# A change to a kernel

A Trainium2 kernel in raw Bass. Each change is traced through the code before it is run; then its result is given, and at the end why.

## The inputs

From the reference program:

~~~python
kernel_name = 'mk_xattn_ffn_d1_seqx_r4_0d354f'
~~~

The reference program's inputs, by name, type and shape:

~~~text
x: float32 [4, 512, 256]
ctx_1024: float32 [4, 512, 256]
mask_Bx1x1xS2_ff0: float32 [4, 1, 1, 512]
L0_xattn_W_Q: float32 [16, 256, 64]
L0_xattn_W_K: float32 [16, 256, 64]
L0_xattn_W_V: float32 [16, 256, 64]
L0_xattn_W_O: float32 [16, 64, 256]
L0_xattn_b_Q: float32 [16, 64]
L0_xattn_b_K: float32 [16, 64]
L0_xattn_b_V: float32 [16, 64]
L0_xattn_b_O: float32 [256]
L0_ffn_shared_w1: float32 [512, 256]
L0_ffn_shared_w2: float32 [256, 512]
L0_ffn_expert_w1: float32 [8, 512, 256]
L0_ffn_expert_w2: float32 [8, 256, 512]
L0_ffn_router_w: float32 [8, 256]
L0_ffn_ln_gamma: float32 [256]
L0_ffn_ln_beta: float32 [256]
~~~

## The kernel

This version passes the check below. Parts that the changes do not touch are left out, as marked.

~~~python
from contextlib import ExitStack
import concourse.bass as bass
from concourse import mybir
F32 = mybir.dt.float32
F32R = mybir.dt.float32r
U32 = mybir.dt.uint32
I32 = mybir.dt.int32
ALU = mybir.AluOpType
ACT = mybir.ActivationFunctionType
AX = mybir.AxisListType
P = 128
B, S, D = 4, 512, 256
T = B * S
NT = T // P
KT = D // P
H, DH = 16, 64
HP = H // 2
QT = S // P
F = 512
FT = F // P
NE = 8
EPS = 1e-5
# ... lines 23 to 28 left out
S_ALL = P * QT * (QT + 1) // 2
T_UNITS = [[0], [1, 3], [2]]
T_W = [S - P * j for j in range(QT)]
T_OFF = {0: 0, 1: T_W[0], 3: T_W[0] + T_W[1], 2: T_W[0] + T_W[1] + T_W[3]}
def wait_alone(eng, s, value, passed):
    eng.wait_ge(s, value)
    eng.sem_inc(passed, 1)
def attention(nc, ap, zt):
    with ExitStack() as ctx:
        def sb(name, shape, dt=F32):
            return ctx.enter_context(nc.sbuf_tensor(name, shape, dt))
# ... lines 40 to 44 left out
def attention_seen_keys(nc, x, ctx_t, mask, wkqv, bkq_d, ident_d, zt, xh, xl, lowest, future):
    ctx = ExitStack()
    with ctx:
        def sb(name, shape, dt=F32):
            return ctx.enter_context(nc.sbuf_tensor(name, shape, dt))
        def sem(name):
            return ctx.enter_context(nc.semaphore(name))
# ... lines 52 to 54 left out
        ident = sb("ident", [P, P])
# ... lines 56 to 60 left out
        stats = sb("stats", [P, 2, QT, 6])
        mv = sb("mv", [P, 2, QT, 2])
        var_eps = sb("var_eps", [P, 2, QT])
        neg_half = sb("neg_half", [P, QT])
        rstd = sb("rstd", [P, 2, QT])
# ... lines 66 to 72 left out
        NSB = 4
        sc = sb("sc", [P, NSB, S_ALL])
        mx = sb("mx", [P, NSB, QT])
# ... lines 76 to 83 left out
        pps = ctx.enter_context(nc.psum_tensor("pps", [P, 2, 512], F32))
        SB_ = [(0, 0), (0, P), (1, 0), (2, 0)]
# ... lines 86 to 89 left out
        s_zero, s_gp, s_tab, passed = sem("s_zero"), sem("s_gp"), sem("s_tab"), sem("passed")
# ... lines 91 to 98 left out
        C = {s_wkq: 16, s_wv: 16, s_skq: 3, s_sv: 2, s_proj: 3 * B, s_hi: 4 * B, s_lo: 4 * B,
# ... lines 100 to 102 left out
        def at(turn, s, k):
            return turn * C[s] + (C[s] + k)
# ... lines 105 to 108 left out
        def split(index, last=False):
# ... lines 110 to 112 left out
        def projected(index, last=False):
# ... lines 114 to 124 left out
        def schedule(eng, step):
            for k in range(-5, 0):
                step(0, k, False)
            with eng.Fori(0, HP - 1) as hp:
                for k in range(NH):
                    step(hp, k, False)
            for k in range(NH):
                step(HP - 1, k, True)
# ... lines 133 to 152 left out
            def turn(hp, last):
                if not last:
                    sp.wait_ge(s_skq, at(hp, s_skq, C[s_skq]))
                    sp.dma_start(wraw[:, 0:2], wkqv[hp + 1, :, 0:2]).then_inc(s_wkq, 16)
                    sp.wait_ge(s_sv, at(hp, s_sv, C[s_sv]))
                    sp.dma_start(wraw[:, 2], wkqv[hp + 1, :, 2]).then_inc(s_wv, 16)
                for u in range(B):
                    sp.wait_ge(s_za, at(hp, s_za, 2 * u + 2))
                    sp.dma_start(zt[hp, :, u * S:(u + 1) * S], zz[:, u % 2]).then_inc(s_zo[u % 2], 16)
# ... lines 162 to 167 left out
        def _(pool):
# ... lines 169 to 179 left out
            def power(b):
                pool.wait_ge(s_ve, b + 1)
                pool.tensor_tensor(rstd[:, b % 2], var_eps[:, b % 2], neg_half[:], ALU.pow).then_inc(s_rstd, 1)
# ... lines 183 to 216 left out
            def step(turn, k, last_turn):
                if head(k + 2, last_turn):
                    n = k + 2
                    wait_alone(pool, s_rc, at(turn, s_rc, n + 1), passed)
                    for i in range(QT):
                        e = sc[:, n % NSB, S_OFF[i]:S_OFF[i] + S_W[i]]
                        pool.tensor_tensor(e, e, rc[:, n % NSB, i:i + 1].to_broadcast([P, S_W[i]]), ALU.mult).then_inc(s_nrm, 1)
                if not last_turn:
                    if k == 1:
                        split_kq(turn, 1)
                    if k == 4:
                        split_v(turn, 1)
            schedule(pool, step)
        @block.tensor
        def _(pe):
# ... lines 232 to 243 left out
            def project(turn, which, u, last_turn, between=None):
# ... lines 245 to 270 left out
            def scores(turn, n):
# ... lines 272 to 274 left out
                for i in range(QT):
                    bank, col = SB_[i]
# ... lines 277 to 286 left out
            def turn_probs(turn, n, units):
                if 0 in units:
                    pe.wait_ge(s_nrm, at(turn, s_nrm, 4 * n + 4))
                for m in units:
                    tiles = T_UNITS[m]
# ... lines 292 to 311 left out
            def step(turn, k, last_turn):
# ... lines 313 to 330 left out
        def _(act):
# ... lines 332 to 347 left out
            def high(turn, which, u, last_turn):
                n = unit(which, u)
                act.wait_ge(s_proj, at(turn, s_proj, projected(n, last_turn)))
                src = pps[:, n % 2, :]
# ... lines 352 to 354 left out
                elif which == Q_:
                    for s in range(2):
                        rows = slice(s * DH, (s + 1) * DH)
# ... lines 358 to 376 left out
            def z_copy(turn, n):
                u, s = n // 2, n % 2
                rows = slice(s * DH, (s + 1) * DH)
# ... lines 380 to 383 left out
            def step(turn, k, last_turn):
                if k >= 0:
                    probs_high(turn, k)
                if head(k + 2, last_turn):
                    exps(turn, k + 2)
                for which, u in step_projections(k, last_turn):
                    high(turn, which, u, last_turn)
                if k >= 0:
                    z_copy(turn, k)
            schedule(act, step)
        @block.vector
        def _(dve):
# ... lines 396 to 435 left out
            def low(turn, which, u, last_turn):
                n = unit(which, u)
                src = pps[:, n % 2, :]
# ... lines 439 to 442 left out
                elif which == Q_:
                    for s in range(2):
                        rows = slice(s * DH, (s + 1) * DH)
# ... lines 446 to 459 left out
            def masked_max(turn, n):
# ... lines 461 to 463 left out
                for i in range(QT):
                    bank, col = SB_[i]
# ... lines 466 to 470 left out
            def negate_max(turn, n):
# ... lines 472 to 475 left out
                dve.tensor_tensor(lowest[:, u], lowest[:, u], mx[:, n % NSB, :], ALU.min).then_inc(s_low, 1)
            def reciprocal(turn, n):
                dve.wait_ge(s_exp, at(turn, s_exp, 4 * n + 4))
                dve.reciprocal(rc[:, n % NSB, :], rs[:, n % NSB, :]).then_inc(s_rc, 1)
            def probs_low(turn, n, m):
# ... lines 481 to 483 left out
                dve.tensor_tensor(pl[:, n % 2, o:o + w], tps[:, g % 2, 0:w], ph[:, n % 2, o:o + w].bitcast(F32),
                                  ALU.subtract).then_inc(s_pl, 1)
            def z_add(turn, n):
                u, s = n // 2, n % 2
                rows = slice(s * DH, (s + 1) * DH)
                dve.wait_ge(s_zc, at(turn, s_zc, n + 1))
                dve.tensor_tensor(zz[rows, u % 2, :], zps[DH:P, :], zz[rows, u % 2, :], ALU.add).then_inc(s_za, 1)
            def step(turn, k, last_turn):
# ... lines 492 to 512 left out
def attention_all_keys(nc, ap, zt, xh, xl, lowest, future):
    ctx = ExitStack()
    with ctx:
        def sb(name, shape, dt=F32):
            return ctx.enter_context(nc.sbuf_tensor(name, shape, dt))
        def sem(name):
            return ctx.enter_context(nc.semaphore(name))
        ident, ones = sb("ident_a", [P, P]), sb("ones_a", [P, P])
# ... lines 521 to 531 left out
        sc = sb("sc_a", [P, S])
        mx, nm, rs, rc = (sb(n, [P, 1]) for n in ("mx_a", "nm_a", "rs_a", "rc_a"))
        pt = sb("pt", [P, QT, P])
        zz = sb("zz_a", [P, S])
        pps = ctx.enter_context(nc.psum_tensor("pps_a", [P, 3, S], F32))
# ... lines 537 to 541 left out
        a_in, a_gp, a_near, a_count, a_again, passed = (sem(n) for n in (
            "a_in", "a_gp", "a_near", "a_count", "a_again", "a_passed"))
        a_ld, a_kqv, a_copy, a_vt, a_sc, a_vec, a_nm, a_exp, a_p, a_pt, a_ptc, a_z, a_out = (sem(n) for n in (
            "a_ld", "a_kqv", "a_copy", "a_vt", "a_sc", "a_vec", "a_nm", "a_exp", "a_p", "a_pt", "a_ptc", "a_z", "a_out"))
        UNITS = [(s, i) for s in range(2) for i in range(QT)]
        C = {a_ld: 48, a_kqv: 1, a_copy: 3, a_vt: 1, a_sc: 8, a_vec: 63, a_nm: 8, a_exp: 8, a_p: 8, a_pt: 8, a_ptc: 8,
             a_z: 8, a_out: 16}
        block = ctx.enter_context(nc.Block())
        def loops(eng, turn):
            eng.wait_ge(a_again, 1)
# ... lines 552 to 557 left out
        def _(sp):
            sp.dma_start(ident[:], ap["ident"]).then_inc(a_in, 16)
            sp.dma_start(bias[:], ap["bkq"]).then_inc(a_in, 16)
            def turn(hp, b, at):
                sp.wait_ge(a_out, at(a_out, 0))
                sp.dma_start(w[:], ap["wkqv"][hp]).then_inc(a_ld, 16)
                sp.dma_start(mask[:], ap["mask"][b]).then_inc(a_ld, 16)
                sp.dma_start(c[:], ap["ctx_t"].rearrange("p k (b n) -> b p k n", b=B)[b]).then_inc(a_ld, 16)
                sp.wait_ge(a_z, at(a_z, 8))
                sp.wait_ge(a_vec, at(a_vec, C[a_vec]))
                sp.dma_start(zt.rearrange("h p (b n) -> h b p n", b=B)[hp, b], zz[:]).then_inc(a_out, 16)
# ... lines 569 to 581 left out
        def _(pe):
# ... lines 583 to 585 left out
            def turn(hp, b, at):
# ... lines 587 to 598 left out
                for g, (s, i) in enumerate(UNITS):
                    rows = slice(s * DH, (s + 1) * DH)
                    pe.wait_ge(a_z, at(a_z, g))
                    pe.matmul(sps[:], kqv[rows, 1, i * P:(i + 1) * P], kqv[rows, 0, :], start=True, stop=True).then_inc(a_sc, 1)
# ... lines 603 to 612 left out
        def _(act):
            def turn(hp, b, at):
                for g in range(len(UNITS)):
                    act.wait_ge(a_nm, at(a_nm, g + 1))
                    act.activation(sc[:], sc[:], ACT.Exp, bias=nm[:], scale=SCALE, accum_out=rs[:]).then_inc(a_exp, 1)
            loops(act, turn)
        @block.vector
        def _(dve):
            dve.memset(ones[:], 1.0).then_inc(a_near, 1)
            dve.scalar_tensor_tensor(out=near[:], in0=lowest[:], scalar=-W8 * FAR_BELOW, in1=future[:],
                                     op0=ALU.add, op1=ALU.is_lt).then_inc(a_near, 1)
            dve.wait_ge(a_near, 2)
            dve.tensor_reduce(nears[:], near[:].rearrange("p b i -> p (b i)"), AX.X, ALU.add).then_inc(a_near, 1)
# ... lines 626 to 631 left out
            def turn(hp, b, at):
                done = [0]
                def link(ins):
                    done[0] += 1
                    ins.then_inc(a_vec, 1)
                    dve.wait_ge(a_vec, at(a_vec, done[0]))
# ... lines 638 to 642 left out
                for which in (0, 1):
                    dve.tensor_scalar(kqv[:, which, :], pps[:, which, :], bias[:, bass.ds(hp, 1), which], None, ALU.add).then_inc(a_copy, 1)
# ... lines 645 to 647 left out
                for g, (s, i) in enumerate(UNITS):
# ... lines 649 to 658 left out
                    dve.tensor_scalar(nm[:], mx[:], -SCALE, None, ALU.mult).then_inc(a_nm, 1)
                    dve.wait_ge(a_exp, at(a_exp, g + 1))
                    link(dve.reciprocal(rc[:], rs[:]))
                    dve.tensor_scalar(sc[:], sc[:], rc[:], None, ALU.mult).then_inc(a_p, 1)
                    dve.wait_ge(a_pt, at(a_pt, g + 1))
                    dve.tensor_copy(pt[:], tps[:]).then_inc(a_ptc, 1)
                    dve.wait_ge(a_z, at(a_z, g + 1))
                    link(dve.tensor_copy(zz[s * DH:(s + 1) * DH, diag], zps[s * DH:(s + 1) * DH, :]))
                assert done[0] == C[a_vec], done
# ... lines 668 to 673 stand in the diff
            return ctx.enter_context(nc.sbuf_tensor(name, shape, dt))
        keep = {
            "x2": sb("x2", [P, NT, D]),
            "h": sb("h", [P, NT, D]),
            "slot": sb("slot", [P, NT], U32),
            "prob": sb("prob", [P, NT]),
            "expert": sb("expert", [P, NA], I32),
            "ident": sb("ident2", [P, P]),
            "t1": sb("t1", [P, NE + 1, KT, F], F32R),
            "t2": sb("t2", [P, NE + 1, FT, D], F32R),
            "s1": sb("s1", [P, NE + 1, F]),
            "s2": sb("s2", [P, NE + 1, D]),
# ... lines 686 to 688 left out
def route(nc, ap, zt, rows_in, x2, h, slot, prob, expert, ident, t1, t2, s1, s2):
    ctx = ExitStack()
    with ctx:
        def sb(name, shape, dt=F32):
            return ctx.enter_context(nc.sbuf_tensor(name, shape, dt))
        def sem(name):
            return ctx.enter_context(nc.semaphore(name))
        wo = sb("wo", [P, HP, D])
# ... lines 697 to 709 stand in the diff
        rstd = sb("rstd2", [P, QT])
        neg_half = sb("neg_half2", [P, QT])
        numbers = sb("numbers", [P, NA])
        before = sb("before", [P, P])
# ... lines 714 to 719 left out
        ends = sb("ends", [P, 2, NE])
        first = sb("first", [P, NE])
        pos = sb("pos", [P, NT, NE])
        fslot = sb("fslot", [P, NT])
# ... lines 724 to 775 stand in the diff
                pool.sem_inc(s, c)
            pool.memset(zero[:], 0.0).then_inc(r_gp, 1)
            pool.memset(neg_half[:], -0.5).then_inc(r_gp, 1)
            pool.memset(ones[:], 1.0).then_inc(r_gp, 1)
            pool.iota(numbers[:], pattern=[[1, NA]], base=0, channel_multiplier=0,
                      allow_small_or_imprecise_dtypes=True).then_inc(r_gp, 1)
            pool.wait_ge(r_gp, 4)
            pool.affine_select(out=before[:], in_=ones[:], compare_op=ALU.is_gt, fill=0.0, base=0,
# ... lines 784 to 794 stand in the diff
                pool.tensor_tensor(hb, hb, rows[:, 1:2, :].to_broadcast([P, QT, D]), ALU.mult).then_inc(r_hg, 1)
                pool.wait_ge(r_hx, at(b, r_hx, 0))
# ... lines 797 to 837 stand in the diff
            pe.wait_ge(r_bv, 1)
# ... lines 839 to 850 stand in the diff
                pe.wait_ge(r_add, at(b, r_add, 4 * k + 4))
                pe.matmul(wps[:, 0, :], ones[:], wsum[:, k % 2, 0:F], start=True, stop=True)
                pe.matmul(wps[:, 1, 0:D], ones[:], wsum[:, k % 2, F:], start=True, stop=True).then_inc(r_sum, 1)
            def logits(b):
                pe.wait_ge(r_h, at(b, r_h, 1))
                pe.wait_ge(r_hc, at(b, r_hc, 0))
                for kt in range(KT):
                    for t in range(QT):
                        last = pe.transpose(hps[:, kt, t * P:(t + 1) * P], hx[:, t, kt * P:(kt + 1) * P], ident[:])
                last.then_inc(r_ht, 1)
                pe.wait_ge(r_hc, at(b, r_hc, 1))
                pe.wait_ge(r_e, at(b, r_e, 0))
                for t in range(QT):
# ... lines 864 to 877 stand in the diff
            pe.matmul(cps[:, 0], before[:], hot[:], start=True, stop=True)
# ... lines 879 to 959 stand in the diff
                    done[0] += 1
                    ins.then_inc(r_link, 1)
                    dve.wait_ge(r_link, at(b, r_link, done[0]))
                def wide(v):
                    return v.rearrange("p (t o) -> p t o", o=1).to_broadcast([P, QT, NE])
                m, e, below, cand = (small[:, n] for n in range(4))
# ... lines 966 to 973 stand in the diff
                link(dve.reciprocal(pr, es))
                link(dve.tensor_tensor(prob[:].rearrange("p (b t) -> p b t", b=B)[:, b], pr, em, ALU.mult))
                link(dve.tensor_tensor(below, e, wide(em), ALU.is_lt))
                link(dve.scalar_tensor_tensor(out=cand, in0=below, scalar=float(NE), in1=iota, op0=ALU.mult, op1=ALU.add))
# ... lines 978 to 990 stand in the diff
            def link(ins):
                done[0] += 1
                ins.then_inc(r_tail, 1)
                dve.wait_ge(r_tail, done[0])
            rank, total = cps[:, 0], cps[:, 1]
            link(dve.tensor_copy(count[:, 0], total))
            src, dst = 0, 1
            for k in (1, 2, 4, 8):
                link(dve.tensor_copy(count[:, dst, 0:k], count[:, src, 0:k]))
                link(dve.tensor_tensor(count[:, dst, k:], count[:, src, k:], count[:, src, 0:NT - k], ALU.add))
                src, dst = dst, src
# ... lines 1002 to 1013 left out
            link(dve.tensor_tensor(first[:], ends[:, a], first[:], ALU.subtract))
            link(dve.tensor_tensor(pos[:], count[:, src], total, ALU.subtract))
            link(dve.tensor_tensor(pos[:], pos[:], rank, ALU.add))
            link(dve.scalar_tensor_tensor(out=pos[:], in0=first[:].rearrange("p (o n) -> p o n", o=1).to_broadcast([P, NT, NE]),
# ... lines 1018 to 1030 stand in the diff
    with ctx:
        def sb(name, shape, dt=F32):
            return ctx.enter_context(nc.sbuf_tensor(name, shape, dt))
        def ps(name):
            return ctx.enter_context(nc.psum_tensor(name, [P, 2, 512], F32))
        def sem(name):
            return ctx.enter_context(nc.semaphore(name))
        hb = sb("hb", [P, 2, D])
        hh, hl = sb("hh", [P, 2, KT, P], F32R), sb("hl", [P, 2, KT, P], F32R)
        zf = sb("zf", [P, 2, F])
# ... lines 1041 to 1059 stand in the diff
            if not isinstance(j, int) or 2 * j + m >= 0:
                eng.wait_ge(s, j * 2 + (m + 1))
        def after_dma(eng, s, n):
            j, m = n
            if not isinstance(j, int) or 2 * j + m >= 0:
                eng.wait_ge(s[m % 2], j * 16 + 16 * (m // 2 + 1))
        def there(n):
            j, m = n
            return not isinstance(j, int) or 0 <= 2 * j + m < NA
        def number(n):
            return n[0] * 2 + n[1]
        def schedule(eng, step):
            def at(m):
                return lambda k: (0, m + k)
            for m in LEAD:
                step(at(m))
            with eng.Fori(0, BODY) as j:
                for m in (LEAD.stop, LEAD.stop + 1):
                    step(lambda k, m=m: (j, m + k))
            for m in (NA - 2, NA - 1, NA):
                step(at(m))
        block = ctx.enter_context(nc.Block())
        @block.sync
        def _(sp):
# ... lines 1084 to 1089 stand in the diff
                step(lambda k, m=m: (0, m + k))
# ... lines 1091 to 1121 stand in the diff
                return pe.value_load(expert[0:1, bass.ds(number(n), 1)], min_val=0, max_val=NE)
            def step(i):
                n = i(2)
                if there(n):
# ... lines 1126 to 1151 left out
                if there(n):
# ... lines 1153 to 1157 left out
                    for v, j in parts:
                        last = pe.matmul(yps[:, k, 0:D], v[:, k, j, :], t2[:, bass.ds(e, 1), j, :].rearrange("p o n -> p (o n)"),
                                         start=((v, j) == parts[0]), stop=((v, j) == parts[-1]))
                    last.then_inc(f_y, 1)
            schedule(pe, step)
# ... lines 1163 to 1168 stand in the diff
                    after(act, f_ht, n)
                    after(act, f_f, i(0))
                    act.activation(hh[:, k].rearrange("p t n -> p (t n)"), hps[:, k, 0:D], ACT.Copy).then_inc(f_hh, 1)
                n = i(0)
# ... lines 1173 to 1176 left out
                    act.activation(gh[:, k].rearrange("p t n -> p (t n)"), gps[:, k, :], ACT.Copy).then_inc(f_gh, 1)
                n = i(1)
                if there(n):
                    k = n[1] % 2
# ... lines 1181 to 1187 stand in the diff
                return dve.value_load(expert[0:1, bass.ds(number(n), 1)], min_val=0, max_val=NE)
            def step(i):
                n = i(2)
                if there(n):
                    k = n[1] % 2
                    after(dve, f_hh, n)
                    dve.tensor_tensor(hl[:, k].rearrange("p t n -> p (t n)"), hps[:, k, 0:D],
                                      hh[:, k].bitcast(F32).rearrange("p t n -> p (t n)"), ALU.subtract).then_inc(f_hl, 1)
                n = i(1)
                if there(n):
# ... lines 1198 to 1201 left out
                    dve.tensor_tensor(zf[:, k], fps[:, k, :], s1[:, bass.ds(e, 1), :].rearrange("p o n -> p (o n)"), ALU.mult).then_inc(f_z, 1)
                n = i(0)
                if there(n):
                    k = n[1] % 2
                    after(dve, f_gh, n)
                    dve.tensor_tensor(gl[:, k].rearrange("p t n -> p (t n)"), gps[:, k, :],
                                      gh[:, k].bitcast(F32).rearrange("p t n -> p (t n)"), ALU.subtract).then_inc(f_gl, 1)
                n = i(-1)
                if there(n):
                    k = n[1] % 2
                    e = block_expert(n)
                    after(dve, f_y, n)
# ... lines 1214 to 1225 stand in the diff
    import concourse.bacc as _bacc
    from concourse import mybir as _mybir
    from concourse.bass_utils import run_bass_kernel_spmd as _run
    a = {k: _np.asarray(v) for k, v in inputs.items()}
# ... lines 1230 to 1254 left out
    rows_in, rows_out = (nc.dram_tensor(n, (NA * P, D), _mybir.dt.float32, kind="Internal").ap() for n in ("rows_in", "rows_out"))
# ... lines 1256 to 1258 left out
~~~

## The check

Each version is built for the chip and then run in the instruction-level simulator with its race detector on. The run must end, and the outputs must be finite and agree with the reference within bounds. A version can fail by a data race, a semaphore race, a deadlock, NaN or inf, wrong values, a read of memory that it has not written, or a refusal by the build. The simulator fills memory that was never written with NaN and refuses most reads of bytes that still belong to an earlier tile.

## Change 1, to the kernel above

~~~diff
--- before.py
+++ after.py
@@ -668,6 +668,7 @@
             loops(dve, turn)
 NB = NT + NE - 1
 NA = NT + NB
+NS = NT // 2
 def feed_forward(nc, ap, zt, rows_in, rows_out, out):
     with ExitStack() as ctx:
         def sb(name, shape, dt=F32):
@@ -697,13 +698,14 @@
         rows = sb("rows", [P, 3, D])
         wr = sb("wr", [P, KT, NE])
         bv = sb("bv", [P, HP])
-        bvw = sb("bvw", [P, HP, P])
         zs = sb("zs", [P, 2, HP, P])
         hx = sb("hx", [P, QT, D])
         hs = sb("hs", [P, KT, S])
-        ww = sb("ww", [P, 2, KT * F + FT * D])
-        wa = sb("wa", [P, 2, KT * F + FT * D])
+        bvw = hs[:].rearrange("p k (g n) -> p (k g) n", n=P)
+        ww = sb("ww", [P, 3, KT * F + FT * D])
+        wa = sb("wa", [P, KT * F + FT * D])
         wsum = sb("wsum", [P, 2, F + D])
+        over = sb("over", [P, F + D])
         stats = sb("stats2", [P, QT, 6])
         mv = sb("mv2", [P, QT, 2])
         ve = sb("ve2", [P, QT])
@@ -724,52 +726,65 @@
         ended = sb("ended", [P, NB, NE])
         fexp = sb("fexp", [P, NB])
         zero = sb("zero", [P, D])
-        ops = ctx.enter_context(nc.psum_tensor("ops", [P, 2, 512], F32))
+        NO = 3
+        ops = ctx.enter_context(nc.psum_tensor("ops", [P, NO, 512], F32))
         hps = ctx.enter_context(nc.psum_tensor("hps", [P, 2, 512], F32))
         wps = ctx.enter_context(nc.psum_tensor("wps", [P, 2, 512], F32))
-        rps = ctx.enter_context(nc.psum_tensor("rps", [P, QT, NE], F32))
-        cps = ctx.enter_context(nc.psum_tensor("cps", [P, 2, NT, NE], F32))
+        last_ps = ctx.enter_context(nc.psum_tensor("last_ps", [P, 512], F32))
+        rps = last_ps[:, 0:QT * NE].rearrange("p (t e) -> p t e", t=QT)
+        cps = last_ps[:, 256:512].rearrange("p (a t e) -> p a t e", a=2, t=NT)
         r_in, r_gp, r_x, r_bv, r_bo, r_xb, passed, r_fill = (sem(n) for n in (
             "r_in", "r_gp", "r_x", "r_bv", "r_bo", "r_xb", "r_passed", "r_fill"))
         r_z = [sem("r_z0"), sem("r_z1")]
-        r_w = [sem(f"r_w{k}") for k in range(2)]
-        r_abs, r_sgn, r_add, r_sum, r_size, r_big, r_t = (sem(n) for n in (
-            "r_abs", "r_sgn", "r_add", "r_sum", "r_size", "r_big", "r_t"))
+        r_w = [sem(f"r_w{k}") for k in range(3)]
+        r_abs, r_add, r_sum, r_size, r_over, r_div, r_round, r_t = (sem(n) for n in (
+            "r_abs", "r_add", "r_sum", "r_size", "r_over", "r_div", "r_round", "r_t"))
         r_o, r_res, r_dve, r_link, r_ve, r_pow, r_n2, r_hg, r_h, r_ht, r_hc, r_log, r_e, r_ez = (sem(n) for n in (
             "r_o", "r_res", "r_dve", "r_link", "r_ve", "r_pow", "r_n2", "r_hg", "r_h", "r_ht", "r_hc", "r_log", "r_e", "r_ez"))
-        r_hot, r_cnt, r_tail, r_rows, r_sct, r_hx = sem("r_hot"), sem("r_cnt"), sem("r_tail"), sem("r_rows"), sem("r_sct"), sem("r_hx")
-        NNORM, NSOFT = 5 * QT, 8
-        C = {r_z[0]: 32, r_z[1]: 32, r_o: QT, r_res: QT, r_dve: NNORM, r_link: NSOFT, r_ve: 2, r_pow: 2, r_n2: 1, r_hg: 1,
+        r_hot, r_cnt, r_tail, r_rows, r_hx = sem("r_hot"), sem("r_cnt"), sem("r_tail"), sem("r_rows"), sem("r_hx")
+        NNORM, NSOFT = 2 * QT, 8
+        C = {r_z[0]: 32, r_z[1]: 32, r_o: QT, r_xb: 1, r_res: QT, r_dve: NNORM, r_link: NSOFT, r_ve: 1, r_pow: 1, r_n2: 1, r_hg: 1,
              r_h: 1, r_ht: 1, r_hc: 1, r_hx: 1, r_log: 1, r_e: 1, r_ez: 1,
-             r_w[0]: 32, r_w[1]: 16, r_abs: 3, r_sgn: 3, r_add: 12, r_sum: 3, r_size: 6, r_big: 6, r_t: 6}
+             r_w[0]: 16, r_w[1]: 16, r_w[2]: 16, r_abs: 3, r_add: 12, r_sum: 3, r_size: 6, r_over: 6, r_div: 6, r_round: 3, r_t: 3}
         WK = 3
         TURNS = (NE + 1) // WK
         assert TURNS * WK == NE + 1 and TURNS == B - 1
         W1 = KT * F
         def at(turn, s, k):
             return turn * C[s] + (C[s] + k)
-        def wait_reuse(eng, turn, k):
-            eng.wait_ge(r_t, at(turn, r_t, (0, -2, 2)[k]))
+        def bank(t):
+            return t % NO
+        def turns(eng, turn):
+            with eng.Fori(0, TURNS - 1) as b:
+                turn(b, True)
+            turn(TURNS - 1, False)
         block = ctx.enter_context(nc.Block())
         @block.sync
         def _(sp):
-            for d, s in ((ident, "ident"), (wo, "wo"), (rows, "rows"), (wr, "wr"), (bv, "bv")):
+            for d, s in ((wo, "wo"), (bv, "bv"), (rows, "rows"), (ident, "ident"), (wr, "wr")):
                 sp.dma_start(d[:], ap[s]).then_inc(r_in, 16)
             sp.dma_start(x2[:], ap["x"].rearrange("(t p) d -> p t d", p=P)).then_inc(r_x, 16)
-            def heads_out(b):
+            def heads_out(b, tiles=range(QT)):
                 zv = zt.rearrange("h p (b t q) -> b t p h q", b=B, q=P)
-                for t in range(QT):
+                for t in tiles:
                     sp.wait_ge(r_o, at(b, r_o, t - 1))
                     sp.dma_start(zs[:, t % 2], zv[b, t]).then_inc(r_z[t % 2], 16)
-            heads_out(0)
+            def weights(b):
+                for k in range(WK):
+                    sp.wait_ge(r_t, at(b, r_t, k - 2))
+                    sp.dma_start(ww[:, k], ap["w"][b * WK + k]).then_inc(r_w[k], 16)
+            def turn(b, more):
+                heads_out(b + 1)
+                if more:
+                    weights(b + 1)
+            heads_out(0, (0, 1))
+            weights(0)
+            heads_out(0, (2, 3))
             sp.wait_ge(r_gp, 1)
-            sp.dma_start(rows_in[T:].rearrange("(n p) d -> p n d", p=P),
+            sp.dma_start(rows_in[NS * P:(NS + NB) * P].rearrange("(n p) d -> p n d", p=P),
                          zero[:].rearrange("p (o d) -> p o d", o=1).to_broadcast([P, NB, D])).then_inc(r_fill, 16)
-            with sp.Fori(0, B - 1) as b:
-                for k in range(WK):
-                    wait_reuse(sp, b, k)
-                    sp.dma_start(ww[:, k % 2], ap["w"][b * WK + k]).then_inc(r_w[k % 2], 16)
-                heads_out(b + 1)
+            turns(sp, turn)
+            sp.wait_ge(r_fill, 16)
         @block.gpsimd
         def _(pool):
             for s, c in C.items():
@@ -784,11 +799,12 @@
                                pattern=[[1, P]], channel_multiplier=-1).then_inc(r_gp, 1)
             pool.wait_ge(r_x, 16)
             pool.wait_ge(r_bv, 2)
-            pool.tensor_tensor(x2[:], x2[:], rows[:, 0:1, :].to_broadcast([P, NT, D]), ALU.add).then_inc(r_xb, 1)
-            def powers(b):
-                for k in range(2):
-                    pool.wait_ge(r_ve, at(b, r_ve, k + 1))
-                    pool.tensor_tensor(rstd[:], ve[:], neg_half[:], ALU.pow).then_inc(r_pow, 1)
+            def add_bias(b):
+                xb = x2[:].rearrange("p (b t) d -> p b t d", b=B)[:, b]
+                pool.tensor_tensor(xb, xb, rows[:, 0:1, :].to_broadcast([P, QT, D]), ALU.add).then_inc(r_xb, 1)
+            def power(b):
+                pool.wait_ge(r_ve, at(b, r_ve, 1))
+                pool.tensor_tensor(rstd[:], ve[:], neg_half[:], ALU.pow).then_inc(r_pow, 1)
             def scale_shift(b):
                 hb = h[:].rearrange("p (b t) d -> p b t d", b=B)[:, b]
                 wait_alone(pool, r_n2, at(b, r_n2, 1), passed)
@@ -797,41 +813,31 @@
                 wait_alone(pool, r_hg, at(b, r_hg, 1), passed)
                 pool.tensor_tensor(hx[:], hb, rows[:, 2:3, :].to_broadcast([P, QT, D]), ALU.add).then_inc(r_h, 1)
             def size_sums(b, k):
-                a1 = wa[:, k % 2, 0:W1].rearrange("p (t n) -> p t n", t=KT)
-                a2 = wa[:, k % 2, W1:].rearrange("p (t n) -> p t n", t=FT)
-                pool.wait_ge(r_sum, at(b, r_sum, k - 1 if k != 1 else -1))
+                a1 = wa[:, 0:W1].rearrange("p (t n) -> p t n", t=KT)
+                a2 = wa[:, W1:].rearrange("p (t n) -> p t n", t=FT)
+                pool.wait_ge(r_sum, at(b, r_sum, (0, -1, 1)[k]))
                 wait_alone(pool, r_abs, at(b, r_abs, k + 1), passed)
                 pool.tensor_tensor(wsum[:, k % 2, 0:F], a1[:, 0], a1[:, 1], ALU.add).then_inc(r_add, 1)
                 pool.tensor_tensor(wsum[:, k % 2, F:], a2[:, 0], a2[:, 1], ALU.add).then_inc(r_add, 1)
                 for j in range(2, FT):
                     wait_alone(pool, r_add, at(b, r_add, 4 * k + j), passed)
                     pool.tensor_tensor(wsum[:, k % 2, F:], wsum[:, k % 2, F:], a2[:, j], ALU.add).then_inc(r_add, 1)
-            def ternary(b, k):
-                pool.wait_ge(r_sgn, at(b, r_sgn, k + 1))
-                wait_alone(pool, r_big, at(b, r_big, 2 * k + 2), passed)
-                e = b * WK + k
-                pool.tensor_tensor(t1[:, bass.ds(e, 1)].rearrange("p o t n -> p (o t n)"), wa[:, k % 2, 0:W1], ww[:, k % 2, 0:W1],
-                                   ALU.mult).then_inc(r_t, 1)
-                pool.tensor_tensor(t2[:, bass.ds(e, 1)].rearrange("p o t n -> p (o t n)"), wa[:, k % 2, W1:], ww[:, k % 2, W1:],
-                                   ALU.mult).then_inc(r_t, 1)
-            powers(0)
+            def turn(b, more):
+                add_bias(b + 1)
+                if more:
+                    for k in range(WK - 1):
+                        size_sums(b + 1, k)
+                power(b + 1)
+                scale_shift(b + 1)
+                if more:
+                    size_sums(b + 1, WK - 1)
+            add_bias(0)
+            for k in range(WK - 1):
+                size_sums(0, k)
+            power(0)
             scale_shift(0)
-            with pool.Fori(0, B - 1) as b:
-                size_sums(b, 0)
-                size_sums(b, 1)
-                ternary(b, 0)
-                size_sums(b, 2)
-                ternary(b, 1)
-                powers(b + 1)
-                ternary(b, 2)
-                scale_shift(b + 1)
-            pool.wait_ge(r_fill, 16)
-            pool.wait_ge(r_rows, 16 * B)
-            pool.wait_ge(r_hx, at(B - 1, r_hx, 1))
-            pool.wait_ge(r_tail, TAIL)
-            for t in range(NT):
-                pool.indirect_dma_start(rows_in, bass.IndirectOffsetOnAxis(ap=slot[:, t:t + 1], axis=0), h[:, t, :], None).then_inc(r_sct, 16)
-            pool.wait_ge(r_sct, 16 * NT)
+            size_sums(0, WK - 1)
+            turns(pool, turn)
         @block.tensor
         def _(pe):
             pe.wait_ge(r_in, 80)
@@ -839,12 +845,12 @@
             for g in range(HP):
                 last = pe.matmul(wps[:, 1, 0:D], bvw[:, g, :], wo[:, g, :], start=(g == 0), stop=(g == HP - 1))
             last.then_inc(r_bo, 1)
-            def project(b):
-                for t in range(QT):
+            def project(b, tiles=range(QT)):
+                for t in tiles:
                     pe.wait_ge(r_z[t % 2], at(b, r_z[t % 2], 16 * (t // 2 + 1)))
-                    pe.wait_ge(r_res, at(b, r_res, t - 1))
+                    pe.wait_ge(r_res, at(b, r_res, max(t - NO + 1, 0)))
                     for g in range(HP):
-                        last = pe.matmul(ops[:, t % 2, 0:D], zs[:, t % 2, g, :], wo[:, g, :], start=(g == 0), stop=(g == HP - 1))
+                        last = pe.matmul(ops[:, bank(t), 0:D], zs[:, t % 2, g, :], wo[:, g, :], start=(g == 0), stop=(g == HP - 1))
                     last.then_inc(r_o, 1)
             def sizes(b, k):
                 pe.wait_ge(r_size, at(b, r_size, 2 * k))
@@ -864,14 +870,17 @@
                     for kt in range(KT):
                         last = pe.matmul(rps[:, t, :], hs[:, kt, t * P:(t + 1) * P], wr[:, kt, :], start=(kt == 0), stop=(kt == 1))
                 last.then_inc(r_log, 1)
+            def turn(b, more):
+                sizes(b, 0)
+                project(b + 1, (0,))
+                sizes(b, 1)
+                project(b + 1, (1, 2))
+                sizes(b, 2)
+                project(b + 1, (3,))
+                logits(b)
             pe.wait_ge(r_gp, 3)
             project(0)
-            with pe.Fori(0, B - 1) as b:
-                sizes(b, 0)
-                sizes(b, 1)
-                project(b + 1)
-                sizes(b, 2)
-                logits(b)
+            turns(pe, turn)
             logits(B - 1)
             pe.wait_ge(r_hot, B)
             pe.wait_ge(r_gp, 5)
@@ -879,81 +888,74 @@
             pe.matmul(cps[:, 1], ones[:], hot[:], start=True, stop=True).then_inc(r_cnt, 1)
         @block.scalar
         def _(act):
-            def weights(b, k):
-                act.wait_ge(r_w[k % 2], at(b, r_w[k % 2], 16 * (k // 2 + 1)))
-                act.activation(wa[:, k % 2], ww[:, k % 2], ACT.Abs).then_inc(r_abs, 1)
-                act.wait_ge(r_abs, at(b, r_abs, k + 1))
-                act.activation(ww[:, k % 2], ww[:, k % 2], ACT.Sign).then_inc(r_sgn, 1)
-            def router(b):
+            def sizes(b, k):
+                act.wait_ge(r_w[k], at(b, r_w[k], 16))
+                act.wait_ge(r_add, at(b, r_add, 4 * k))
+                act.activation(wa[:], ww[:, k], ACT.Abs).then_inc(r_abs, 1)
+            def router(b, loop_half=False):
                 act.wait_ge(r_ht, at(b, r_ht, 1))
                 act.wait_ge(r_log, at(b, r_log, 0))
                 act.activation(hs[:], hps[:], ACT.Copy).then_inc(r_hc, 1)
                 act.activation(h[:].rearrange("p (b t) d -> p b t d", b=B)[:, b], hx[:], ACT.Copy).then_inc(r_hx, 1)
                 wait_alone(act, r_hx, at(b, r_hx, 1), passed)
-                act.dma_start(rows_in[0:T].rearrange("(b t p) d -> b p t d", b=B, p=P)[b],
+                at_row = b * S if loop_half else (NB * P + b * S)
+                act.dma_start(rows_in[bass.ds(at_row, S)].rearrange("(t p) d -> p t d", p=P),
                               h[:].rearrange("p (b t) d -> p b t d", b=B)[:, b]).then_inc(r_rows, 16)
                 act.wait_ge(r_e, at(b, r_e, 1))
                 act.activation(small[:, 1], small[:, 0], ACT.Exp).then_inc(r_ez, 1)
-            with act.Fori(0, B - 1) as b:
-                for k in range(WK):
-                    weights(b, k)
-                router(b)
+            def turn(b, more):
+                if more:
+                    for k in range(WK):
+                        sizes(b + 1, k)
+                router(b, more)
+            for k in range(WK):
+                sizes(0, k)
+            turns(act, turn)
             router(B - 1)
+            act.wait_ge(r_rows, 16 * B)
         @block.vector
         def _(dve):
             dve.wait_ge(r_in, 80)
-            dve.tensor_copy(bvw[:], bv[:].rearrange("p (h o) -> p h o", o=1).to_broadcast([P, HP, P])).then_inc(r_bv, 1)
+            dve.tensor_copy(bvw, bv[:].rearrange("p (h o) -> p h o", o=1).to_broadcast([P, HP, P])).then_inc(r_bv, 1)
             dve.wait_ge(r_bo, 1)
             dve.tensor_tensor(rows[:, 0, :], rows[:, 0, :], wps[:, 1, 0:D], ALU.add).then_inc(r_bv, 1)
-            dve.wait_ge(r_xb, 1)
+            def tile(v, b, t):
+                return v[:, bass.ds(b * QT + t, 1), :].rearrange("p o d -> p (o d)")
+            def residual(b, t):
+                dve.wait_ge(r_xb, at(b, r_xb, 1))
+                dve.wait_ge(r_o, at(b, r_o, t + 1))
+                dve.tensor_tensor(tile(x2, b, t), ops[:, bank(t), 0:D], tile(x2, b, t), ALU.add).then_inc(r_res, 1)
             def norms(b):
-                done = [0]
-                def link(ins):
-                    done[0] += 1
-                    ins.then_inc(r_dve, 1)
-                    dve.wait_ge(r_dve, at(b, r_dve, done[0]))
-                def tile(v, t):
-                    return v[:, bass.ds(b * QT + t, 1), :].rearrange("p o d -> p (o d)")
-                def norm(src, k):
-                    for t in range(QT):
-                        dve.bn_stats(stats[:, t, :], tile(src, t)).then_inc(r_dve, 1)
-                    done[0] += QT
-                    wait_alone(dve, r_dve, at(b, r_dve, done[0]), passed)
-                    for t in range(QT):
-                        dve.bn_aggr(mv[:, t, :], stats[:, t, :]).then_inc(r_dve, 1)
-                    done[0] += QT
-                    wait_alone(dve, r_dve, at(b, r_dve, done[0]), passed)
-                    dve.tensor_scalar(ve[:], mv[:, :, 1], EPS, None, ALU.add).then_inc(r_ve, 1)
-                    dve.wait_ge(r_pow, at(b, r_pow, k + 1))
-                    for t in range(QT):
-                        last = dve.tensor_scalar(tile(h, t), tile(src, t), mv[:, t, 0:1], rstd[:, t:t + 1], ALU.subtract, ALU.mult)
-                        if k == 0:
-                            last.then_inc(r_dve, 1)
-                    if k == 0:
-                        done[0] += QT
-                        wait_alone(dve, r_dve, at(b, r_dve, done[0]), passed)
-                    else:
-                        last.then_inc(r_n2, 1)
+                wait_alone(dve, r_res, at(b, r_res, QT), passed)
                 for t in range(QT):
-                    dve.wait_ge(r_o, at(b, r_o, t + 1))
-                    dve.tensor_tensor(tile(x2, t), ops[:, t % 2, 0:D], tile(x2, t), ALU.add).then_inc(r_res, 1)
-                wait_alone(dve, r_res, at(b, r_res, QT), passed)
-                norm(x2, 0)
-                norm(h, 1)
-                assert done[0] == C[r_dve], done
+                    dve.bn_stats(stats[:, t, :], tile(x2, b, t)).then_inc(r_dve, 1)
+                wait_alone(dve, r_dve, at(b, r_dve, QT), passed)
+                for t in range(QT):
+                    dve.bn_aggr(mv[:, t, :], stats[:, t, :]).then_inc(r_dve, 1)
+                dve.wait_ge(r_dve, at(b, r_dve, 2 * QT))
+                dve.tensor_scalar(ve[:], mv[:, :, 1], 1.0 + EPS, EPS * EPS, ALU.mult, ALU.add).then_inc(r_ve, 1)
+                dve.wait_ge(r_pow, at(b, r_pow, 1))
+                for t in range(QT):
+                    last = dve.tensor_scalar(tile(h, b, t), tile(x2, b, t), mv[:, t, 0:1], rstd[:, t:t + 1], ALU.subtract, ALU.mult)
+                last.then_inc(r_n2, 1)
             def weights(b, k):
                 e = bass.ds(b * WK + k, 1)
                 sc1, sc2 = s1[:, e, :].rearrange("p o n -> p (o n)"), s2[:, e, :].rearrange("p o n -> p (o n)")
                 dve.wait_ge(r_sum, at(b, r_sum, k + 1))
                 dve.tensor_scalar(sc1, wps[:, 0, :], 1.0 / D, 1e-5, ALU.mult, ALU.max).then_inc(r_size, 1)
                 dve.tensor_scalar(sc2, wps[:, 1, 0:D], 1.0 / F, 1e-5, ALU.mult, ALU.max).then_inc(r_size, 1)
-                dve.wait_ge(r_size, at(b, r_size, 2 * k + 2))
-                a1 = wa[:, k % 2, 0:W1].rearrange("p (t n) -> p t n", t=KT)
-                a2 = wa[:, k % 2, W1:].rearrange("p (t n) -> p t n", t=FT)
-                dve.scalar_tensor_tensor(out=a1, in0=a1, scalar=2.0, in1=s1[:, e, :].to_broadcast([P, KT, F]),
-                                         op0=ALU.mult, op1=ALU.is_gt).then_inc(r_big, 1)
-                dve.scalar_tensor_tensor(out=a2, in0=a2, scalar=2.0, in1=s2[:, e, :].to_broadcast([P, FT, D]),
-                                         op0=ALU.mult, op1=ALU.is_gt).then_inc(r_big, 1)
+                wait_alone(dve, r_size, at(b, r_size, 2 * k + 2), passed)
+                dve.reciprocal(over[:, 0:F], sc1).then_inc(r_over, 1)
+                dve.reciprocal(over[:, F:], sc2).then_inc(r_over, 1)
+                dve.wait_ge(r_over, at(b, r_over, 2 * k + 2))
+                for first, size, tiles, sc in ((0, W1, KT, over[:, 0:F]), (W1, FT * D, FT, over[:, F:])):
+                    wv = ww[:, k, first:first + size].rearrange("p (t n) -> p t n", t=tiles)
+                    dve.tensor_tensor(wv, wv, sc.rearrange("p (o n) -> p o n", o=1).to_broadcast([P, tiles, size // tiles]), ALU.mult).then_inc(r_div, 1)
+                dve.wait_ge(r_div, at(b, r_div, 2 * k + 2))
+                dve.tensor_scalar(ww[:, k], ww[:, k], ROUND, ROUND, ALU.add, ALU.subtract).then_inc(r_round, 1)
+                dve.wait_ge(r_round, at(b, r_round, k + 1))
+                dve.tensor_scalar(t1[:, e].rearrange("p o t n -> p (o t n)"), ww[:, k, 0:W1], 1.0, -1.0, ALU.min, ALU.max)
+                dve.tensor_scalar(t2[:, e].rearrange("p o t n -> p (o t n)"), ww[:, k, W1:], 1.0, -1.0, ALU.min, ALU.max).then_inc(r_t, 1)
             def softmax(b):
                 done = [0]
                 def link(ins):
@@ -966,8 +968,8 @@
                 mx, em, es, ix, pr = (tiny[:, n] for n in range(5))
                 iota = numbers[:, 0:NE].rearrange("p (o n) -> p o n", o=1).to_broadcast([P, QT, NE])
                 dve.wait_ge(r_log, at(b, r_log, 1))
-                link(dve.tensor_reduce(mx, rps[:], AX.X, ALU.max))
-                dve.tensor_tensor(m, rps[:], wide(mx), ALU.subtract).then_inc(r_e, 1)
+                link(dve.tensor_reduce(mx, rps, AX.X, ALU.max))
+                dve.tensor_tensor(m, rps, wide(mx), ALU.subtract).then_inc(r_e, 1)
                 dve.wait_ge(r_ez, at(b, r_ez, 1))
                 link(dve.tensor_reduce(em, e, AX.X, ALU.max))
                 link(dve.tensor_reduce(es, e, AX.X, ALU.add))
@@ -978,13 +980,20 @@
                 link(dve.tensor_reduce(ix, cand, AX.X, ALU.min))
                 dve.tensor_tensor(hot[:].rearrange("p (b t) e -> p b t e", b=B)[:, b], iota, wide(ix), ALU.is_equal).then_inc(r_hot, 1)
                 assert done[0] == C[r_link], done
+            def turn(b, more):
+                weights(b, 0)
+                residual(b + 1, 0)
+                weights(b, 1)
+                residual(b + 1, 1)
+                residual(b + 1, 2)
+                weights(b, 2)
+                residual(b + 1, 3)
+                norms(b + 1)
+                softmax(b)
+            for t in range(QT):
+                residual(0, t)
             norms(0)
-            with dve.Fori(0, B - 1) as b:
-                weights(b, 0)
-                weights(b, 1)
-                norms(b + 1)
-                weights(b, 2)
-                softmax(b)
+            turns(dve, turn)
             softmax(B - 1)
             dve.wait_ge(r_cnt, 1)
             done = [0]
@@ -1018,13 +1027,14 @@
                                           scalar=float(P), in1=pos[:], op0=ALU.mult, op1=ALU.add))
             link(dve.tensor_tensor(pos[:], pos[:], hot[:], ALU.mult))
             link(dve.tensor_reduce(fslot[:], pos[:], AX.X, ALU.add))
-            link(dve.tensor_scalar(slot[:], fslot[:], float(T), None, ALU.add))
+            link(dve.tensor_scalar(slot[:], fslot[:], float(NS * P), None, ALU.add))
             link(dve.tensor_tensor(ended[:], numbers[:, 0:NB].rearrange("p (n o) -> p n o", o=1).to_broadcast([P, NB, NE]),
                                    end.to_broadcast([P, NB, NE]), ALU.is_ge))
             link(dve.tensor_reduce(fexp[:], ended[:], AX.X, ALU.add))
-            link(dve.tensor_scalar(expert[:, NT:NA], fexp[:], 1.0, float(NE), ALU.add, ALU.min))
-            link(dve.tensor_scalar(expert[:, 0:NT], numbers[:, 0:NT], 0.0, None, ALU.mult))
+            link(dve.tensor_scalar(expert[:], numbers[:], 0.0, None, ALU.mult))
+            link(dve.tensor_scalar(expert[:, NS:NS + NB], fexp[:], 1.0, float(NE), ALU.add, ALU.min))
             assert done[0] == TAIL, done[0]
+ROUND = 1.5 * 2.0 ** 23
 TAIL = 29
 def run_experts(nc, rows_in, rows_out, out, x2, h, slot, prob, expert, ident, t1, t2, s1, s2):
     ctx = ExitStack()
@@ -1041,19 +1051,18 @@
         gf = sb("gf", [P, 2, F])
         gh, gl = sb("gh", [P, 2, FT, P], F32R), sb("gl", [P, 2, FT, P], F32R)
         yb = sb("yb", [P, 2, D])
-        GB = 4
-        ysh = sb("ysh", [P, GB, D])
-        yrt = sb("yrt", [P, GB, D])
+        ysh = sb("ysh", [P, NT, D])
+        yrt = sb("yrt", [P, NT, D])
         hps, fps, gps, yps = ps("hps3"), ps("fps"), ps("gps"), ps("yps")
         f_ld = [sem("f_ld0"), sem("f_ld1")]
         f_st = [sem("f_st0"), sem("f_st1")]
         f_ht, f_hh, f_hl, f_f, f_z, f_silu, f_gt, f_gh, f_gl, f_y, f_yb, passed = (sem(n) for n in (
             "f_ht", "f_hh", "f_hl", "f_f", "f_z", "f_silu", "f_gt", "f_gh", "f_gl", "f_y", "f_yb", "f_passed"))
-        f_sh = [sem(f"f_sh{k}") for k in range(GB)]
-        f_rt = [sem(f"f_rt{k}") for k in range(GB)]
+        f_sh = [sem(f"f_sh{k}") for k in range(NS + 1)]
+        f_rt, f_sct = sem("f_rt"), sem("f_sct")
         f_mid, f_sum, f_out = sem("f_mid"), sem("f_sum"), sem("f_out")
-        LEAD = range(-4, 3)
-        BODY = (NA - 5) // 2
+        LEAD = range(-4, NS - 3)
+        BODY = (NA - 2 - LEAD.stop) // 2
         assert LEAD.stop + 2 * BODY == NA - 2
         def after(eng, s, n):
             j, m = n
@@ -1084,6 +1093,8 @@
             def step(i):
                 n = i(4)
                 if there(n):
+                    if isinstance(n[0], int) and n[1] == NS:
+                        sp.wait_ge(f_sct, 16 * NT)
                     after(sp, f_ht, i(2))
                     sp.dma_start(hb[:, n[1] % 2], rows_in.rearrange("(n p) d -> n p d", p=P)[number(n)]).then_inc(f_ld[n[1] % 2], 16)
             for m in LEAD:
@@ -1091,31 +1102,28 @@
             with sp.Fori(0, BODY - 1) as j:
                 for m in (LEAD.stop, LEAD.stop + 1):
                     step(lambda k, m=m: (j, m + k))
-            sh = rows_out.rearrange("(t p) d -> t p d", p=P)
-            for s in range(2):
-                sp.wait_ge(f_st[s], 16 * ((NA + 1 - s) // 2))
-            for t in range(NT):
-                if t >= GB:
-                    sp.wait_ge(f_mid, t - GB + 1)
-                sp.dma_start(ysh[:, t % GB], sh[t]).then_inc(f_sh[t % GB], 16)
+            sh = rows_out.rearrange("(t p) d -> p t d", p=P)
+            for n in (NS - 2, NS - 1):
+                sp.wait_ge(f_st[n % 2], 16 * (n // 2 + 1))
+            sp.dma_start(ysh[:, 0:NS], sh[:, 0:NS]).then_inc(f_sh[0], 16)
+            for t in range(NS, NT):
+                n = NB + t
+                sp.wait_ge(f_st[n % 2], 16 * (n // 2 + 1))
+                sp.dma_start(ysh[:, t], sh[:, n]).then_inc(f_sh[t - NS + 1], 16)
             for t in range(NT):
                 sp.wait_ge(f_sum, t + 1)
                 sp.dma_start(out.rearrange("(t p) d -> t p d", p=P)[t], x2[:, t, :]).then_inc(f_out, 16)
             sp.wait_ge(f_out, 16 * NT)
         @block.gpsimd
         def _(pool):
-            def step(i):
-                n = i(-1)
-                if there(n):
-                    after(pool, f_yb, n)
-                    pool.dma_start(rows_out.rearrange("(n p) d -> n p d", p=P)[number(n)], yb[:, n[1] % 2]).then_inc(f_st[n[1] % 2], 16)
-            schedule(pool, step)
-            for s in range(2):
-                pool.wait_ge(f_st[s], 16 * ((NA + 1 - s) // 2))
             for t in range(NT):
-                if t >= GB:
-                    pool.wait_ge(f_sum, t - GB + 1)
-                pool.indirect_dma_start(yrt[:, t % GB, :], None, rows_out, bass.IndirectOffsetOnAxis(ap=slot[:, t:t + 1], axis=0)).then_inc(f_rt[t % GB], 16)
+                pool.indirect_dma_start(rows_in, bass.IndirectOffsetOnAxis(ap=slot[:, t:t + 1], axis=0), h[:, t, :], None).then_inc(f_sct, 16)
+            for n in (NS + NB - 2, NS + NB - 1):
+                pool.wait_ge(f_st[n % 2], 16 * (n // 2 + 1))
+            for t in range(NT):
+                pool.indirect_dma_start(yrt[:, t, :], None, rows_out[0:(NS + NB) * P], bass.IndirectOffsetOnAxis(ap=slot[:, t:t + 1], axis=0)).then_inc(f_rt, 16)
+            pool.wait_ge(f_sh[0], 16)
+            pool.tensor_tensor(x2[:, 0:NS], x2[:, 0:NS], ysh[:, 0:NS], ALU.add).then_inc(f_mid, 1)
         @block.tensor
         def _(pe):
             def block_expert(n):
@@ -1163,6 +1171,9 @@
         @block.scalar
         def _(act):
             def step(i):
+                n = i(-2)
+                if there(n):
+                    store(n)
                 n = i(2)
                 if there(n):
                     k = n[1] % 2
@@ -1181,7 +1192,11 @@
                     after(act, f_z, n)
                     after(act, f_gt, i(-1))
                     act.activation(gf[:, k], zf[:, k], ACT.Silu).then_inc(f_silu, 1)
+            def store(n):
+                after(act, f_yb, n)
+                act.dma_start(rows_out.rearrange("(n p) d -> n p d", p=P)[number(n)], yb[:, n[1] % 2]).then_inc(f_st[n[1] % 2], 16)
             schedule(act, step)
+            store((0, NA - 1))
         @block.vector
         def _(dve):
             def block_expert(n):
@@ -1214,12 +1229,15 @@
                     after_dma(dve, f_st, i(-3))
                     dve.tensor_tensor(yb[:, k], yps[:, k, 0:D], s2[:, bass.ds(e, 1), :].rearrange("p o n -> p (o n)"), ALU.mult).then_inc(f_yb, 1)
             schedule(dve, step)
+            dve.wait_ge(f_rt, 16 * NT)
             for t in range(NT):
-                dve.wait_ge(f_sh[t % GB], 16 * (t // GB + 1))
-                dve.tensor_tensor(x2[:, t, :], x2[:, t, :], ysh[:, t % GB], ALU.add).then_inc(f_mid, 1)
-                dve.wait_ge(f_mid, t + 1)
-                dve.wait_ge(f_rt[t % GB], 16 * (t // GB + 1))
-                dve.scalar_tensor_tensor(out=x2[:, t, :], in0=yrt[:, t % GB], scalar=prob[:, t:t + 1], in1=x2[:, t, :],
+                if t < NS:
+                    dve.wait_ge(f_mid, 1)
+                else:
+                    dve.wait_ge(f_sh[t - NS + 1], 16)
+                    dve.tensor_tensor(x2[:, t, :], x2[:, t, :], ysh[:, t], ALU.add).then_inc(f_mid, 1)
+                    dve.wait_ge(f_mid, t - NS + 2)
+                dve.scalar_tensor_tensor(out=x2[:, t, :], in0=yrt[:, t], scalar=prob[:, t:t + 1], in1=x2[:, t, :],
                                          op0=ALU.mult, op1=ALU.add).then_inc(f_sum, 1)
 def kernel(**inputs):
     import numpy as _np
~~~

### Trace

1. Hunks in order.
 - Constants: NS = 8, with NB = 23 and NA = 39.
 - Route SBUF: `bvw` becomes a view of `hs`, `ww` gets 3 slots, `wa` gets 1, `over` is new.
 - Route PSUM: `ops` has 3 banks; `rps` and `cps` share `last_ps`. Semaphores r_over, r_div, r_round are new; r_sgn, r_big, r_sct go; the C table changes.
 - SP: order of loads, `weights`, the fill range, a closing r_fill wait.
 - Pool: `add_bias` per batch, one `power`, no `ternary`, no scatter.
 - PE: `project` in pieces. ACT: `sizes` a turn ahead, moved row stores. DVE: `residual`, one norm, rounding instead of comparison.
 - Tail: slot base NS*P, expert table.
 - run_experts: scatter moved here, LEAD longer, stores moved to ACT, full ysh/yrt, new final sums.

2. Space. `ww` grows 16 to 24 KiB, `wa` shrinks 16 to 8, `bvw` loses 4, `over` adds 3: route shrinks by 1 KiB. In run_experts ysh and yrt go from 4 to 16 KiB each. The keep tensors are 16+16+36+36+18+9 = 131 KiB plus under 1; the working tiles hb, hh, hl, zf, gf, gh, gl, yb make 24; ysh and yrt 32. About 188 KiB is below the roughly 208 KiB usable. PSUM in route is 3+2+2+1 = 8 banks, which fits exactly.

3. Does the `bvw` alias collide with `hs`? DVE writes it (r_bv 1), PE reads it in the bias matmuls. ACT first writes `hs` after r_ht, incremented by a later PE transpose, and PE matmuls complete in program order. The shape is 2x4 groups of 128 = [P, 8, 128]. Closed.

4. Can `rps` and `cps` in one bank collide? `cps` matmuls follow `pe.wait_ge(r_hot, B)`; the fourth r_hot comes from the last instruction of softmax(3), after both `rps` reads. The start flag clears bits, not data, and no group is open. The views are columns 0:32 and 256:512, 2x128 wide. Closed.

5. `ops` banks are t % 3 = 0,1,2,0. `max(t - NO + 1, 0)` gives 0,0,0,1: tiles 0 to 2 wait for all residuals of the batch before, tile 3 for residual 0, which read bank 0. Correct.

6. `ww` slots. r_t has C = 3. For turn b+1, slot k waits 3(b+1)+3+k-2 = 3b+4+k, the value after weights(b,k). In turn 0 the waits are 1, 2, 3 against a preload of 3. r_w[k] then has one DMA per turn, so at(b, r_w[k], 16) is unambiguous. ACT's Abs read precedes DVE's in-place write by r_abs, r_add, r_sum. The single `wa` waits r_add at 4k, hence all earlier adds. `wsum` waits (0,-1,1) match slots 0,1,0.

7. Is there a cycle across the turns? For b = 0, PE runs sizes(0,0) after Pool's size_sums(0,0), which needs ww[0] and preloaded r_sum = 3. Pool then does size_sums(0,1), power(0), scale_shift(0), size_sums(0,2); the last needs r_sum 4 from PE sizes(0,0).
 In Pool turn(0), size_sums(1,0) needs PE sizes(0,2), ahead of logits(0) on PE, and ACT sizes(1,0). ACT sizes(1,2) needs r_add of size_sums(1,1) and r_t of weights(0,2); neither needs router(0), which comes later on ACT.
 DVE norms(1) needs Pool power(1), which stands after size_sums(1,1). scale_shift(1) waits on router(0)'s r_hx, which needs only logits(0)'s transposes. SP's heads_out(1) needs project(1,0) and (1,1), each ahead of any wait for weights(1). No cycle. The last turn (b = 2) omits the work for the weights of b + 1; logits(3), router(3), softmax(3) follow.

8. The norm. Two plain normalizations give (x-m)/sqrt(v+eps) with variance v/(v+eps); the second divides by sqrt(v/(v+eps)+eps). The product is (x-m)/sqrt(v(1+eps)+eps²), exactly `1.0 + EPS, EPS * EPS`. r_dve counts 4+4 = NNORM; r_ve and r_pow one each. The mean is `mv[:, t, 0:1]`, waited through 2*QT.

9. The ternary weights. The old form was sign(w) where 2|w| > s. The new one is round(w/s) clamped to ±1, with 1.5*2^23 added and subtracted. The Trainium skill's VectorE page says compute is FP32 internally, so the intermediate is rounded to an integer, ties to even: 0.5 becomes 0, as the strict comparison gave. The reciprocal moves only values within about 1e-7 of the threshold. RAW steps are waited by r_size, r_over, r_div, r_round (6, 6, 6, 3 per turn). `ROUND` is a module global read at call time. t1's write has no increment, but t2's later one on the in-order engine has r_t.

10. Bias and residual. r_xb preloaded 1 gives at(b, r_xb, 1) = b+2, after add_bias(b). Pool's r_bv 2 wait precedes every size_sums, so PE's overwrite of `wps` follows DVE's bias read.

11. Row layout. Batches 0 and 1 go to b*512, blocks 0 to 7. For b = 2, 23*128+1024 = 3968 = block 31; b = 3 is block 35. Fill covers 8 to 30. The slot base is 1024, with 23 routed blocks; expert[:] is zeroed, then columns 8:31 are written. Two tail links are replaced by two, so TAIL = 29 stands.

12. Are the removed scatter waits replaced? SP ends route with r_fill 16, ACT with r_rows 64, and DVE's tail links wait each result. The scatter is in the next Block; its start behind the previous Block is the same boundary over which expert and t1 already pass between engines. Whether the boundary is a barrier is not printed, but existing reads need it.

13. Scatter against loads. SP loads blocks 0 to 7 while the scatters write rows from 1024 up; the block-8 load waits f_sct 256, all sixteen. Real bytes are disjoint. Would a detector that charges the whole `rows_in` object? The passing code already left sixteen scatters unordered with each other, which such accounting would have put in doubt. Residual risk only.

14. The pipeline. LEAD is -4..4, BODY = (39-2-5)//2 = 16, and 5+32 = 37. SP loads 0 to 8, then j up to 14 gives 9 to 38. The largest i(2) in the body is 30+6+2 = 38. ACT stores n-2: body 3 to 34, tail 35, 36, 37, then 38. At step m ACT waits yb of m-2, made in DVE step m-1, whose f_st wait is for store m-4, issued at ACT step m-2. The printed waits need no later ACT step; some PE lines are left out.

15. The end. SP waits stores 6 and 7 (64 each); one parity's stores are serial, since DVE waits f_st before reusing yb. Pool waits stores 29 and 30 (240, 256), gathers from the first 31 blocks, and ACT may still store 31 to 38. DVE waits f_rt 256, the full total. f_mid: Pool gives 1, which DVE takes before its own first increment, then 2 to 9. f_sh index 1 to 8 fits 9 semaphores. Tile t at or above 8 reads block 23+t = 31 to 38, matching step 11.

16. Weighing: no fault stands. The riskiest new access is the scatter running beside SP's loads of `rows_in`; it is closed by the base `float(NS * P)` and `sp.wait_ge(f_sct, 16 * NT)`. Doubts left are the detector's view of indirect writes and the fp32 intermediate in the rounding. The forecast is a pass.

Verdict before the run: it passes the check (chance of passing: 80 in 100).

### Result

The version passed the check.

## Why change 1 passed

A near version failed with a semaphore race:

~~~text
SemaphoreRace: DVE (I-6132) waits for semaphore $223 f_sh1 >= 16, which can be met by SP (I-4682) (incremented it to 16) and also by SP (I-4690) (incremented it to 48): on hardware the wait may pass after either.
~~~

From that version to this one:

~~~diff
--- before.py
+++ after.py
@@ -1059,5 +1059,5 @@
         f_ht, f_hh, f_hl, f_f, f_z, f_silu, f_gt, f_gh, f_gl, f_y, f_yb, passed = (sem(n) for n in (
             "f_ht", "f_hh", "f_hl", "f_f", "f_z", "f_silu", "f_gt", "f_gh", "f_gl", "f_y", "f_yb", "f_passed"))
-        f_sh = [sem(f"f_sh{k}") for k in range(3)]
+        f_sh = [sem(f"f_sh{k}") for k in range(NS + 1)]
         f_rt, f_sct = sem("f_rt"), sem("f_sct")
         f_mid, f_sum, f_out = sem("f_mid"), sem("f_sum"), sem("f_out")
@@ -1110,5 +1110,5 @@
                 n = NB + t
                 sp.wait_ge(f_st[n % 2], 16 * (n // 2 + 1))
-                sp.dma_start(ysh[:, t], sh[:, n]).then_inc(f_sh[1 + t % 2], 16)
+                sp.dma_start(ysh[:, t], sh[:, n]).then_inc(f_sh[t - NS + 1], 16)
             for t in range(NT):
                 sp.wait_ge(f_sum, t + 1)
@@ -1235,5 +1235,5 @@
                     dve.wait_ge(f_mid, 1)
                 else:
-                    dve.wait_ge(f_sh[1 + t % 2], 16 * ((t - NS) // 2 + 1))
+                    dve.wait_ge(f_sh[t - NS + 1], 16)
                     dve.tensor_tensor(x2[:, t, :], x2[:, t, :], ysh[:, t], ALU.add).then_inc(f_mid, 1)
                     dve.wait_ge(f_mid, t - NS + 2)
~~~

The easiest place to break is the last reload of `rows_out`. SP issues eight loads, tiles 8 to 15, waiting only for the matching store on `f_st`; no line makes one load wait for an earlier load. Several can therefore be in flight together, so a count shared between them does not say which tile has landed. The version gives each load its own semaphore, `then_inc(f_sh[t - NS + 1], 16)`, and DVE waits `f_sh[t - NS + 1]` for 16, the full count of that one DMA.

In the near version `f_sh[1 + t % 2]` put tiles 8, 10, 12 and 14 on f_sh1. The message says the wait for 16 can be met by I-4682, which raised it to 16, and also by I-4690, which raised it to 48: likely the loads of tiles 8 and 12. The deciding rule is the message's, and the Trainium skill's DMA page agrees: two DMAs in flight on one semaphore can fill each other's count, hence one semaphore per in-flight slot. Three of the shared semaphores that remain are safe by other means: `f_rt` and `f_sct` are waited only at their full 256, and `f_st` is serial per parity because `after_dma(dve, f_st, i(-3))` precedes each reuse of `yb`. What the near version would do on the chip was not run.

The trace in hindsight. The forecast was right. Step 15 came closest: it recounted `f_rt` at 256, `f_st` at 64, 240 and 256, and `f_mid` from 1 to 9, and showed one parity's stores serial. For the loads' semaphores it checked only that "f_sh index 1 to 8 fits 9 semaphores", never that eight loads in flight need separate counts, so the near version's risk was not named. Step 7 is false in "needs only logits(0)'s transposes": `router` also stands behind ACT's `sizes(1, 0)` to `sizes(1, 2)`; those need nothing from it, so no cycle follows. Steps 12 and 14 rest partly on lines left out. The pass settles step 13's doubt about the detector's view of indirect writes, and, within the check's bounds, step 9's rounding.

To carry over. When several DMAs of a short loop may be in flight together and each is waited for separately, check that each has its own semaphore, or that every earlier DMA on it has been waited for before the next is issued.
